# Decayed linear attention layer followed by top-two mixture of eight experts

A Trainium2 kernel in raw Bass, and a series of changes to it. Each change is traced through the code, then its result is given.

The kernel takes eight sequences of 512 tokens through a decayed linear attention and then sends each token to two of eight experts. Each engine runs its own stream of calls, partly unrolled and partly inside `pipelined`, in which the attention of one sequence overlaps the projections of the next and the routing of the one before. `rows` keeps each normalised token as fp16 high and low halves plus four words (token, two weight words, first expert); it is also viewed as `rows_i` and `rows32`, and the gpsimd engine scatters it into `rows_dram`. A second phase reads 39 tiles of 256 rows, runs the expert of each tile and adds the weighted result into `out`. Named semaphores order the engines and the transfers, with thresholds that `Seq` mostly computes from the sequence or tile index, and many buffers alternate by parity.

## The inputs

The reference program's inputs, by name, type and shape:

~~~text
L0_attn_x: float32 [8, 512, 256]
L0_attn_Wq: float32 [256, 256]
L0_attn_Wk: float32 [256, 256]
L0_attn_Wv: float32 [256, 256]
L0_attn_Wo: float32 [256, 256]
L0_attn_norm_w: float32 [256]
L0_ffn_gate_w: float32 [256, 8]
L0_ffn_dense_1_w: float32 [8, 1024, 256]
L0_ffn_dense_1_b: float32 [8, 1024]
L0_ffn_dense_2_w: float32 [8, 256, 512]
L0_ffn_dense_2_b: float32 [8, 256]
~~~

## The kernel

This version passes the check below. Parts that the changes do not touch are left out, as marked.

~~~python
import math
from contextlib import ExitStack
import concourse.bass as bass
from concourse import mybir
ALU = mybir.AluOpType
ACT = mybir.ActivationFunctionType
AX = mybir.AxisListType.X
F32 = mybir.dt.float32
F16 = mybir.dt.float16
I32 = mybir.dt.int32
P = 128
NSEQ, L, D = 8, 512, 256
T = NSEQ * L
C = L // P
KD = D // P
NH = KD
HALF = P // 2
E, FF = 8, 512
FJ = FF // P
RT = 256
SR = RT // P
REGION = T + RT
SPARE = E * REGION
NT = 2 * T // RT + E - 1
ROW = 2 * D + 8
WORDS = ROW // 2
SX = 2.0 ** 11
SW = 2.0 ** 8
SH = 2.0 ** 8
ALPHA, LIMIT = 1.702, 9.0
SILU_MAX = ALPHA * LIMIT / (1 + math.exp(-ALPHA * LIMIT))
EPS_LN, EPS_RMS = 1e-5, 1e-6
WCH = 1024
W1COLS, W2COLS = E * KD * 2 * FF, E * FJ * D
NCH = (W1COLS + W2COLS) // WCH
CPS = NCH // NSEQ
SETUP, ROUTE_A, ROUTE_B, PLAN, WSTEPS = 12, 13, 10, 18, 4
CF = {}
_at = 0
for _name, _n in (("ident", P), ("mask", P), ("base", E), ("tie", E), ("eidx", E), ("tile", NT), ("tile_row", NT),
                  ("half", C), ("ones", E), ("low", 1), ("tok", T // P)):
    CF[_name] = (_at, _at + _n)
    _at += _n
CFN = _at
class Seq:
    def __init__(self, j, c):
        self.j, self.c = j, c
        self.n = 2 * j + c
        self.par = c % 2
        self.half = j + c // 2
    def upto(self, per, count=None):
        return self.n * per + (per if count is None else count)
    def upto_half(self, per):
        return self.half * per + per
def build_kernel(nc, x, wqkv, wo, norm_w, gate_w, we, b1, b2, cf, ch, pad, out):
    rows_dram = nc.dram_tensor("dispatched_rows", (SPARE + REGION, WORDS), I32).ap()
    with ExitStack() as ctx:
        def sb(name, shape, dt=F32):
            return ctx.enter_context(nc.sbuf_tensor(name, shape, dt))
        def sem(name):
            return ctx.enter_context(nc.semaphore(name))
        wes = sb("wes", [P, 2, W1COLS + W2COLS], F16)
        wst = sb("wst", [P, 2, WCH])
        wp = sb("wp", [P, 2, 3, KD, D], F16)
        wos = sb("wos", [P, NH, D])
        nws = sb("nws", [P, NH])
        gws = sb("gws", [P, KD, E])
        b1s = sb("b1s", [P, E * 2 * FJ])
        b2s = sb("b2s", [2, E * D], F16)
        ones2 = sb("ones2", [2, P], F16)
        cfs = sb("cfs", [P, CFN])
        chs = sb("chs", [P, 3 * P], F16)
# ... lines 73 to 102 left out
        gg = sb("gg", [P, NH, C - 1])
        rt = sb("rt", [P, 6, C, E])
        rc = sb("rc", [P, 8, C])
        msel = sb("msel", [P, C, E], F16)
        wsig = sb("wsig", [P, 2, C])
        cnt = sb("cnt", [P, E])
        dest = sb("dest", [P, 2, 2, C], I32)
        plan = sb("plan", [P, 4, E])
        plani = sb("plani", [P, 3, E], I32)
        pt = sb("pt", [P, 4, NT])
        roff = sb("roff", [P, NT], I32)
        etab = sb("etab", [P, NT], I32)
        pads = sb("pads", [P, SR, WORDS], I32)
        meta = sb("meta", [P, 2, SR, 3])
        token = sb("token", [P, 2, SR], I32)
        wrow = sb("wrow", [P, 2, 2, SR])
        ps = ctx.enter_context(nc.psum_tensor("ps", [P, 8, 512], F32))
        def bank(i):
            return ps[:, i, :]
        def bank16(i):
            return ps[:, i, :].bitcast(F16)
        def const(name):
            a, b = CF[name]
            return cfs[:, a:b]
        identh, upper, ones16 = chs[:, 0:P], chs[:, P:2 * P], chs[:, 2 * P:3 * P]
        ident = const("ident")
        names = """x_in0 x_in1 xr_in x2_out small_in wq_in wo_in const_in st_in0 st_in1 pads_in pad_out zero_out
            setup split_high split_low we_scaled we_high we_low
            ln1_stats ln1_mv ln1_var rstd1 xn_ready xh_ready xl_ready t1_done xT_ready kp_done qp_done vp_done
            sig_k dec_ready sig_q v_ready scan_prep scan_done mid_done rmid_done e_done q_done qt_ready re_done kt_ready
            a_done at_ready kt_done kts_ready kv_done sm_ready ot_done ots_ready sq_ready ss_done ssv_ready rms_ready
# ... lines 134 to 136 left out
        S = {n: sem(n) for n in names}
# ... lines 138 to 141 left out
        def flat(t):
            names = " ".join("abcde"[:len(t.shape) - 1])
            return t[:].rearrange(f"p {names} -> p ({names})") if len(t.shape) > 2 else t[:]
        def xTm(i):
            return flat(xT)[:, i.par * 4 * RT:(i.par + 1) * 4 * RT].rearrange("p (q t) -> p q t", t=RT)
        def silu_of(i):
            return flat((kk, qq)[i.par]).rearrange("p (q t) -> p q t", t=RT)
        def value_of(i):
            return flat((ff, at)[i.par]).rearrange("p (q t) -> p q t", t=RT)
        def hhl(i):
            return flat((ots, xn2)[i.par]).bitcast(F16).rearrange("p (a q t) -> p a q t", a=2, t=RT)
        def y_of(i):
            return flat(x2T)[:, i.par * SR * D:(i.par + 1) * SR * D].rearrange("p (s d) -> p s d", d=D)
# ... lines 155 to 157 left out
        def wait(eng, name, value):
            if isinstance(value, int) and value <= 0:
                return
            eng.wait_ge(S[name] if isinstance(name, str) else name, value)
        def wait_apart(eng, *waits):
            for name, v in waits:
                wait(eng, name, v)
                if not isinstance(v, int):
                    eng.sem_inc(S["held"], 1)
        def pipelined(eng, first, last, one):
            assert (last - first + 1) % 2 == 0
            with eng.Fori(0, (last - first + 1) // 2) as j:
                for u in range(2):
                    one(j, first + u)
        @block.sync
        def _(sp):
            sp.dma_start(cfs[:], cf).then_inc(S["const_in"], 16)
            sp.dma_start(xs[:, 0], x_v[:, 0:C]).then_inc(x_in[0], 16)
            sp.dma_start(chs[:], ch).then_inc(S["const_in"], 16)
            sp.dma_start(qt[:].rearrange("p a h l -> p (a h l)")[:, 0:3 * KD * D], wqkv).then_inc(S["wq_in"], 16)
            sp.dma_start(xs[:, 1], x_v[:, C:2 * C]).then_inc(x_in[1], 16)
# ... lines 179 to 181 left out
            sp.dma_start(b1s[:], b1).then_inc(S["small_in"], 16)
            for p in range(2):
                sp.dma_start(vv[p:p + 1].rearrange("p a c d -> p (a c d)"), b2).then_inc(S["small_in"], 16)
            sp.dma_start(pads[:], pad).then_inc(S["pads_in"], 16)
            sp.dma_start(xr[:], x_v[:, 0:C]).then_inc(S["xr_in"], 16)
            sp.wait_ge(S["pads_in"], 16)
            sp.dma_start(rows_dram[SPARE:SPARE + RT, :].rearrange("(s p) n -> p s n", p=P), pads[:]).then_inc(S["pad_out"], 16)
            sp.wait_ge(S["setup"], 1)
            sp.dma_start(out_v[:, T // P:T // P + SR, :], resets[:, 0:SR * D].rearrange("p (s d) -> p s d", d=D)).then_inc(S["zero_out"], 16)
            def weights_in(m, slot):
                wait_apart(sp, ("we_low", m - 1))
                sp.dma_start(wst[:, slot], we[:, bass.ds(m * WCH, WCH)]).then_inc(st_in[slot], 16)
            weights_in(0, 0)
            weights_in(1, 1)
            def one(j, c, load=True, keep=True):
                b = Seq(j, c)
                if load:
                    a = Seq(j, c + 2)
                    wait_apart(sp, ("xl_ready", b.upto(1)),
                                   ("ss_done", b.upto(1, 0)))
                    sp.dma_start(xs[:, a.par], x_v[:, bass.ds(a.n * C, C)]).then_inc(x_in[a.par], 16)
                for q in range(CPS if keep else CPS - 2):
                    weights_in(b.n * CPS + 2 + q, (CPS * c + q) % 2)
                wait_apart(sp, ("x2_ready", b.upto(C)))
                sp.dma_start(out_v[:, bass.ds(b.n * C, C)], xr[:]).then_inc(S["x2_out"], 16)
                if keep:
                    wait_apart(sp, ("x2_out", b.upto(16)), ("xn2_ready", b.upto(C)))
                    a = Seq(j, c + 1)
                    sp.dma_start(xr[:], x_v[:, bass.ds(a.n * C, C)]).then_inc(S["xr_in"], 16)
            one(0, 0)
            pipelined(sp, 1, 4, one)
            one(0, 5)
            one(0, 6, load=False)
            one(0, 7, load=False, keep=False)
            sp.wait_ge(S["plan_done"], PLAN)
            for e in range(E):
                row = sp.value_load(plani[0:1, 2, e:e + 1], min_val=0, max_val=SPARE - RT)
                sp.dma_start(rows_dram[bass.ds(row, RT), :].rearrange("(s p) n -> p s n", p=P), pads[:]).then_inc(S["pad_out"], 16)
            sp.wait_ge(S["pad_out"], 16 * (E + 1))
            for i in range(2):
                sp.wait_ge(disp[i], 16 * 2 * C * NSEQ // 2)
            def tile_in(j, c):
                i = Seq(j, c)
                wait_apart(sp, ("tx_done", i.upto(1, -1)),
                               ("meta_ready", i.upto(2, -2)))
                row = sp.value_load(roff[0:1, bass.ds(i.n, 1)], min_val=0, max_val=SPARE)
                sp.dma_start(rows_i[:, i.par, 0:SR], rows_dram[bass.ds(row, RT), :].rearrange("(s p) n -> p s n", p=P)).then_inc(xg_in[i.par], 16)
            for c in range(3):
                tile_in(0, c)
            pipelined(sp, 3, NT - 1, tile_in)
            sp.wait_ge(S["x2_out"], 16 * NSEQ)
            sp.wait_ge(S["zero_out"], 16)
            sp.wait_ge(S["added"], 32 * NT)
        @block.tensor
        def _(pe):
            def chunk(c):
                return slice(c * P, (c + 1) * P)
            def transposed_x(b):
                wait(pe, "y_done", b.upto(2, -2))
                wait(pe, "x2_ready", b.upto(C, -C))
                for part in range(2):
                    wait(pe, ("xh_ready", "xl_ready")[part], b.upto(1))
                    for k in range(KD):
                        for c in range(C):
                            mm = pe.transpose(bank16(part)[:, k * L + c * P:k * L + (c + 1) * P],
                                              xhl[:, part, c, k * P:(k + 1) * P], identh)
                    mm.then_inc(S["t1_done"], 1)
            def three(o, lhs, rhs):
                terms = [(k, a, c) for k in range(KD) for a, c in ((0, 0), (0, 1), (1, 0))]
                for n, (k, a, c) in enumerate(terms):
                    mm = pe.matmul(o, lhs(a, k), rhs(c, k), start=n == 0, stop=n == len(terms) - 1)
                return mm
            def project_heads(b, which, name):
                for h in range(NH):
                    if which == 1:
                        wait(pe, "v_ready", b.upto(2, h - 1))
                        if h == 0:
                            wait(pe, "xT_ready", b.upto(2))
                    else:
                        wait(pe, "sig_k", b.upto(2 * NH, 2 * h + 2))
                    three(bank(2 + h), lambda a, k: wp[:, a, which, k, h * P:(h + 1) * P],
                          lambda a, k: xT[:, a, k, :]).then_inc(S[name], 1)
            def project_v(b):
                for pair in range(2):
                    wait(pe, "q_done", b.upto(NH, pair + 1))
                    for c in range(2 * pair, 2 * pair + 2):
                        mm = three(bank(2 + pair)[:, c % 2 * D:(c % 2 + 1) * D],
                                   lambda a, k: xT[:, a, k, chunk(c)], lambda a, k: wp[:, a, 2, k, :])
                    mm.then_inc(S["vp_done"], 1)
# ... lines 271 to 280 left out
            def keys(b):
                for h in range(NH):
                    wait(pe, "sq_ready", b.upto(NH, h + 1 - NH))
                    for c in range(C - 1):
                        mm = pe.transpose(bank(6 + h)[:, chunk(c)], kk[:, h, chunk(c)], ident)
                    mm.then_inc(S["kt_done"], 1)
            def states(b):
                wait(pe, "at_ready", b.upto(2 * NH))
                wait(pe, "kts_ready", b.upto(NH))
                wait(pe, "v_ready", b.upto(2))
                for h in range(NH):
                    for c in range(C - 1):
                        mm = pe.matmul(bank(4 + h)[:, chunk(c)], kTs[:, h, c, :], vv[:, b.par, c, h * P:(h + 1) * P],
                                       start=True, stop=True)
                mm.then_inc(S["kv_done"], 1)
# ... lines 296 to 305 left out
            def squares(b):
                wait(pe, "sq_ready", b.upto(NH))
                for c in range(C):
                    for h in range(NH):
                        mm = pe.matmul(bank(4)[:, c:c + 1], xs[:, 1 - b.par].rearrange("p c d -> p (c d)")[:, h * L + c * P:h * L + (c + 1) * P],
                                       const("ones")[:, 0:1], start=h == 0, stop=h == NH - 1)
                mm.then_inc(S["ss_done"], 1)
            def mixed(b):
                wait(pe, "x2T_ready", b.upto(KD, 0))
                for c in range(C):
                    for h in range(NH):
                        mm = pe.matmul(bank(c // 2)[:, c % 2 * D:(c % 2 + 1) * D], ots[:, h, chunk(c)], wos[:, h, :],
                                       start=h == 0, stop=h == NH - 1)
                    if c % 2:
                        mm.then_inc(S["y_done"], 1)
            def transposed_x2(b, last=False):
                wait(pe, "xn2_ready", b.upto(C))
                if not last:
                    wait(pe, "xT_ready", b.upto(2, 6))
                for k in range(KD):
                    for c in range(C):
                        mm = pe.transpose(bank(k)[:, chunk(c)], xn2[:, c, k * P:(k + 1) * P], ident)
                    mm.then_inc(S["x2t_done"], 1)
            def gates(b, last=False):
                wait(pe, "x2T_ready", b.upto(KD))
                if not last:
                    wait(pe, "sm_ready", b.upto(5, 10))
                for c in range(C):
                    for k in range(KD):
                        mm = pe.matmul(bank(5)[:, c * E:(c + 1) * E], x2T[:, k, chunk(c)], gws[:, k, :],
                                       start=k == 0, stop=k == KD - 1)
                mm.then_inc(S["lg_done"], 1)
            def ranks(b):
                wait(pe, "route_a", b.upto(ROUTE_A))
                for c in range(C):
                    for d in range(c + 1):
                        mm = pe.matmul(bank(5)[:, 64 + c * E:64 + (c + 1) * E], upper if d == c else ones16, msel[:, d, :],
                                       start=d == 0, stop=d == c)
                for d in range(C):
                    mm = pe.matmul(bank(5)[:, 128:128 + E], ones16, msel[:, d, :], start=d == 0, stop=d == C - 1)
                mm.then_inc(S["rk_done"], 1)
            def one(j, c, f=True, r=True, b_=True):
                a, b, z = Seq(j, c + 1), Seq(j, c), Seq(j, c - 1)
                if b_:
                    scores(b)
                    keys(b)
                    states(b)
                if f:
                    transposed_x(a)
                if r:
                    transposed_x2(z, last=not f)
                if f:
                    project_heads(a, 1, "kp_done")
                if r:
                    gates(z, last=not b_)
                if f:
                    project_heads(a, 0, "qp_done")
                    project_v(a)
                if r:
                    ranks(z)
                if b_:
                    outputs(b)
                    squares(b)
                    mixed(b)
# ... lines 370 to 380 left out
            def tile_transposed(i):
                wait(pe, xg_in[i.par], i.upto_half(16))
                wait(pe, "xtc_ready", i.upto(1, -1))
                for part in range(2):
                    for k in range(KD):
                        for s in range(SR):
                            mm = pe.transpose(bank16(4 + i.par)[:, (2 * part + k) * RT + s * P:(2 * part + k) * RT + (s + 1) * P],
                                              rows[:, i.par, s, part * D + k * P:part * D + (k + 1) * P], identh)
                mm.then_inc(S["tx_done"], 1)
# ... lines 390 to 400 left out
            def down(i, e):
                pe.wait_ge(S["h_ready"], i.upto(4))
                wait(pe, "y_ready", i.upto(SR, -SR))
                for s in range(SR):
                    o = bank(6 + i.par)[:, s * D:(s + 1) * D]
                    pe.matmul(o, ones2[0:2, :], b2s[0:2, bass.ds(e * D, D)], start=True, stop=False)
                    for j in range(FJ):
                        for a, c in ((0, 0), (1, 0), (0, 1)):
                            rhs = wes[:, c, bass.ds(e * (FJ * D) + (W1COLS + j * D), D)]
                            mm = pe.matmul(o, hhl(i)[:, a, j, s * P:(s + 1) * P], rhs, start=False, stop=j == FJ - 1 and (a, c) == (0, 1))
                mm.then_inc(S["g2_done"], 1)
            def tile(j, c, t=True, u=True, d=True):
                i = Seq(j, c)
                if t:
                    tile_transposed(Seq(j, c + 1))
                if u:
                    up(i, pe.value_load(etab[0:1, bass.ds(i.n, 1)], min_val=0, max_val=E - 1))
                if d:
                    z = Seq(j, c - 1)
                    down(z, pe.value_load(etab[0:1, bass.ds(z.n, 1)], min_val=0, max_val=E - 1))
            tile(0, -1, u=False, d=False)
            tile(0, 0, d=False)
            tile(0, 1)
            pipelined(pe, 2, NT - 2, tile)
            tile(0, NT - 1, t=False)
            tile(0, NT, t=False, u=False)
        @block.scalar
        def _(act):
            act.wait_ge(S["wq_in"], 16)
            act.activation(wq_stage, wq_stage, ACT.Copy, scale=SW).then_inc(S["split_high"], 1)
            act.wait_ge(S["split_high"], 1)
            act.activation(wp[:, 0].rearrange("p q k d -> p (q k d)"), wq_stage, ACT.Copy).then_inc(S["split_high"], 1)
            def split_weights(b, q, slot):
                m = b.n * CPS + q
                act.wait_ge(st_in[slot], (CPS * b.j + (CPS * b.c + q) // 2) * 16 + 16)
                act.activation(wst[:, slot], wst[:, slot], ACT.Copy, scale=SW).then_inc(S["we_scaled"], 1)
                act.wait_ge(S["we_scaled"], m + 1)
                act.activation(wes[:, 0, bass.ds(m * WCH, WCH)], wst[:, slot], ACT.Copy).then_inc(S["we_high"], 1)
            def one(j, c, f=True, r=True, b_=True):
                a, b, z = Seq(j, c + 1), Seq(j, c), Seq(j, c - 1)
# ... lines 441 to 490 left out
                if b_:
                    sq = xs[:, 1 - b.par].rearrange("p c d -> p (c d)")
                    for h in range(NH):
                        act.wait_ge(S["ot_done"], b.upto(NH, h + 1))
                        wait(act, "y_done", b.upto(2, 0))
                        act.activation(ots[:, h], bank(6 + h), ACT.Copy).then_inc(S["ots_ready"], 1)
                        act.activation(sq[:, h * L:(h + 1) * L], bank(6 + h), ACT.Square).then_inc(S["sq_ready"], 1)
                    act.wait_ge(S["xn2_ready"], b.upto(C))
                    wait(act, disp[b.par], b.half * (2 * C * 16))
                    act.activation(rows[:, b.par, :, 0:D], xn2[:], ACT.Copy).then_inc(S["rowhi_ready"], 1)
            act.wait_ge(S["setup"], SETUP)
            one(0, -1, r=False, b_=False)
            one(0, 0, r=False)
            pipelined(act, 1, 6, one)
            one(0, 7, f=False)
            one(0, 8, f=False, b_=False)
            def tile(j, c, t=True, u=True):
                i = Seq(j, c)
                if t:
                    a = Seq(j, c + 1)
                    act.wait_ge(S["tx_done"], a.upto(1))
                    wait(act, "g1_done", a.upto(FJ, -FJ))
                    act.activation(xTm(a), bank16(4 + a.par).rearrange("p (q t) -> p q t", t=RT), ACT.Copy).then_inc(S["xtc_ready"], 1)
                if u:
                    e = act.value_load(etab[0:1, bass.ds(i.n, 1)], min_val=0, max_val=E - 1)
                    wait(act, "h_ready", i.upto(4, -4))
                    for q in range(FJ):
                        act.wait_ge(S["g1_done"], i.upto(FJ, q + 1))
                        act.activation(silu_of(i)[:, q, :], bank(q)[:, 0:RT], ACT.Silu, bias=b1s[:, bass.ds(e * 2 * FJ + q, 1)],
                                       scale=ALPHA / (SX * SW)).then_inc(S["sv_ready"], 1)
                        act.activation(value_of(i)[:, q, :], bank(q)[:, RT:2 * RT], ACT.Identity,
                                       bias=b1s[:, bass.ds(e * 2 * FJ + (FJ + q), 1)],
                                       scale=SH / (ALPHA * SX * SW)).then_inc(S["sv_ready"], 1)
# ... lines 524 to 529 left out
        def _(dve):
            def row_stats(b, src, st_, mv_, stats_sem, mv_sem):
                for c in range(C):
                    dve.bn_stats(st_[:, c, :], src[:, c, :]).then_inc(S[stats_sem], 1)
                wait_apart(dve, (S[stats_sem], b.upto(C)))
                for c in range(C):
                    dve.bn_aggr(mv_[:, c, :], st_[:, c, :]).then_inc(S[mv_sem], 1)
            def stats1(a):
                dve.wait_ge(x_in[a.par], a.upto_half(16))
                row_stats(a, xs[:, a.par], st, mv1, "ln1_stats", "ln1_mv")
            def normalise1(a):
                dve.wait_ge(S["rstd1"], a.upto(1))
                for c in range(C):
                    dve.tensor_scalar(xs[:, a.par, c], xs[:, a.par, c], mv1[:, c, 0:1], rs1[:, c:c + 1], ALU.subtract, ALU.mult)\
                        .then_inc(S["xn_ready"], 1)
            def low1(a):
                dve.wait_ge(S["xh_ready"], a.upto(1))
                wait(dve, "t1_done", a.upto(2, 0))
                dve.tensor_tensor(xhl[:, 1], xs[:, a.par], xhl[:, 0], ALU.subtract).then_inc(S["xl_ready"], 1)
            def decays(a):
                d = ff[:].rearrange("p (g s t) -> p g s t", s=2, t=HALF)
# ... lines 551 to 555 left out
                dve.wait_ge(S["scan_prep"], a.upto(2))
                dve.tensor_tensor_scan(ff[:], ff[:], resets[:], 0.0, ALU.mult, ALU.add).then_inc(S["scan_done"], 1)
                dve.wait_ge(S["scan_done"], a.upto(1))
                dve.tensor_copy(dmid[:], d[:, :, 0, HALF - 1]).then_inc(S["mid_done"], 1)
# ... lines 560 to 589 left out
            def states(b):
                dve.wait_ge(S["kv_done"], b.upto(1))
                kv = ps[:, 4:4 + NH, :]
                g = lambda c: gg[:, :, c:c + 1].broadcast_to((P, NH, P))
                dve.tensor_tensor(sm[:, 0], kv[:, :, 0:P], g(0), ALU.mult).then_inc(S["sm_ready"], 1)
                for c in (1, 2):
                    dve.wait_ge(S["sm_ready"], b.upto(5, 2 * c - 1))
                    dve.tensor_tensor(smt[:], kv[:, :, c * P:(c + 1) * P], sm[:, c - 1], ALU.add).then_inc(S["sm_ready"], 1)
                    dve.wait_ge(S["sm_ready"], b.upto(5, 2 * c))
                    dve.tensor_tensor(sm[:, c], smt[:], g(c), ALU.mult).then_inc(S["sm_ready"], 1)
            def low2(z):
                dve.wait_ge(S["rowhi_ready"], z.upto(1))
                dve.tensor_tensor(rows[:, z.par, :, D:2 * D], xn2[:], rows[:, z.par, :, 0:D], ALU.subtract).then_inc(S["rowlo_ready"], 1)
            def over_experts(v):
                return v.unsqueeze(2).broadcast_to((P, C, E))
            def over_tokens(v):
                return v.unsqueeze(1).broadcast_to((P, C, E))
            def chain(name, z, per):
                k = [0]
                def step(ins, hold=True):
                    ins.then_inc(S[name], 1)
                    k[0] += 1
                    if hold:
                        dve.wait_ge(S[name], z.upto(per, k[0]) if z else k[0])
                    return k[0]
                return step, k
            def route_a(z):
                dve.wait_ge(S["lg_done"], z.upto(1))
                step, k = chain("route_a", z, ROUTE_A)
                logits = bank(5)[:, 0:C * E].rearrange("p (c e) -> p c e", e=E)
                for n, src in ((0, logits), (1, rt[:, 2])):
                    step(dve.tensor_reduce(rc[:, 2 * n], src, AX, ALU.max))
                    step(dve.tensor_tensor(rt[:, 0], src, over_experts(rc[:, 2 * n]), ALU.is_equal))
                    step(dve.tensor_tensor(rt[:, 0], rt[:, 0], over_tokens(const("tie")), ALU.mult))
                    step(dve.tensor_reduce(rc[:, 2 * n + 1], rt[:, 0], AX, ALU.max))
                    step(dve.tensor_tensor(rt[:, 1 + 2 * n], rt[:, 0], over_experts(rc[:, 2 * n + 1]), ALU.is_equal))
                    if n == 0:
                        step(dve.scalar_tensor_tensor(out=rt[:, 2], in0=rt[:, 1], scalar=-3e38, in1=logits, op0=ALU.mult, op1=ALU.add))
                step(dve.tensor_tensor(rc[:, 6], rc[:, 0], rc[:, 2], ALU.subtract), hold=False)
                step(dve.tensor_tensor(msel[:], rt[:, 1], rt[:, 3], ALU.add), hold=False)
                assert k[0] == ROUTE_A
            def route_b(z):
                dve.wait_ge(S["rk_done"], z.upto(1))
                step, k = chain("route_b", z, ROUTE_B)
                rank = bank(5)[:, 64:64 + C * E].rearrange("p (c e) -> p c e", e=E)
                step(dve.tensor_tensor(rt[:, 4], rank, over_tokens(cnt[:]), ALU.add))
                step(dve.tensor_tensor(cnt[:], cnt[:], bank(5)[:, 128:128 + E], ALU.add))
                for n in range(2):
                    step(dve.tensor_tensor(rt[:, 5], rt[:, 4], rt[:, 1 + 2 * n], ALU.mult))
                    step(dve.tensor_reduce(rc[:, 4 + n], rt[:, 5], AX, ALU.add))
                step(dve.tensor_copy(dest[:, z.par], rc[:, 4:6]), hold=False)
                dve.wait_ge(S["wsig_ready"], z.upto(2))
                words = rows32[:, z.par]
                step(dve.tensor_scalar(words[:, :, D + 3], rc[:, 1], -1.0, float(E), ALU.mult, ALU.add), hold=False)
                step(dve.tensor_scalar(words[:, :, D + 1], wsig[:, 1], 1 / (SH * SW), None, ALU.mult))
                step(dve.scalar_tensor_tensor(out=words[:, :, D + 2], in0=wsig[:, 0], scalar=1 / (SH * SW), in1=words[:, :, D + 1],
                                              op0=ALU.mult, op1=ALU.subtract), hold=False)
                assert k[0] == ROUTE_B
            def residual(b):
                dve.wait_ge(S["rms_ready"], b.upto(1))
                dve.wait_ge(S["xr_in"], b.upto(16))
                for c in range(C):
                    if c % 2 == 0:
                        dve.wait_ge(S["y_done"], b.upto(2, c // 2 + 1))
                    dve.scalar_tensor_tensor(out=xr[:, c], in0=bank(c // 2)[:, c % 2 * D:(c % 2 + 1) * D], scalar=rms[:, c:c + 1],
                                             in1=xr[:, c], op0=ALU.mult, op1=ALU.add).then_inc(S["x2_ready"], 1)
                dve.wait_ge(S["x2_ready"], b.upto(C))
                row_stats(b, xr, st2, mv2, "ln2_stats", "ln2_mv")
            def normalise2(b):
                dve.wait_ge(S["rstd2"], b.upto(1))
                wait(dve, "x2t_done", b.upto(KD, 0))
                for c in range(C):
                    dve.tensor_scalar(xn2[:, c], xr[:, c], mv2[:, c, 0:1], rs2[:, c:c + 1], ALU.subtract, ALU.mult)\
                        .then_inc(S["xn2_ready"], 1)
            def one(j, c, f=True, r=True, b_=True, s=True):
                a, b, z = Seq(j, c + 1), Seq(j, c), Seq(j, c - 1)
                if b_:
                    masks(b)
                if r:
                    low2(z)
                if f:
                    normalise1(a)
                if b_:
                    states(b)
                if f:
                    low1(a)
                if r:
                    route_a(z)
                if f:
                    decays(a)
                    keys_queries(a)
                if r:
                    route_b(z)
                if b_:
                    dve.wait_ge(S["ss_done"], b.upto(1))
                    dve.tensor_scalar(ssv[:], bank(4)[:, 0:C], 1 / D, EPS_RMS, ALU.mult, ALU.add).then_inc(S["ssv_ready"], 1)
                    residual(b)
                if s:
                    stats1(Seq(j, c + 2))
                if b_:
                    normalise2(b)
# ... lines 691 to 713 left out
            dve.tensor_tensor(wp[:, 1].rearrange("p q k d -> p (q k d)"), wq_stage, wp[:, 0].rearrange("p q k d -> p (q k d)"),
                              ALU.subtract).then_inc(S["split_low"], 1)
            one(0, -1, r=False, b_=False)
            one(0, 0, r=False)
# ... lines 718 to 745 left out
            assert k[0] == PLAN
            def tile(j, c, u=True, d=True):
                i, z = Seq(j, c), Seq(j, c - 1)
                if u:
                    h = flat(xs)[:, 0:FJ * RT]
                    v, g = (t(i).rearrange("p q t -> p (q t)") for t in (value_of, silu_of))
                    hi, lo = (hhl(i)[:, n].rearrange("p q t -> p (q t)") for n in range(2))
                    dve.wait_ge(S["sv_ready"], i.upto(2 * FJ))
                    dve.tensor_scalar(v, v, (LIMIT + 1) * SH / ALPHA, (1 - LIMIT) * SH / ALPHA, ALU.min, ALU.max).then_inc(S["h_ready"], 1)
                    dve.wait_ge(S["h_ready"], i.upto(4, 1))
                    dve.scalar_tensor_tensor(out=h, in0=g, scalar=SILU_MAX, in1=v, op0=ALU.min, op1=ALU.mult).then_inc(S["h_ready"], 1)
                    dve.wait_ge(S["h_ready"], i.upto(4, 2))
                    wait(dve, "g2_done", i.upto(1, -1))
                    dve.tensor_copy(hi, h).then_inc(S["h_ready"], 1)
                    dve.wait_ge(S["h_ready"], i.upto(4, 3))
                    dve.tensor_tensor(lo, h, hi, ALU.subtract).then_inc(S["h_ready"], 1)
                if d:
                    dve.wait_ge(S["g2_done"], z.upto(1))
                    dve.wait_ge(S["w_ready"], z.upto(WSTEPS))
                    wait(dve, "added", z.upto(32, -32))
                    for s in range(SR):
                        dve.tensor_scalar(y_of(z)[:, s], bank(6 + z.par)[:, s * D:(s + 1) * D], wrow[:, z.par, 1, s:s + 1], None,
                                          ALU.mult).then_inc(S["y_ready"], 1)
            tile(0, 0, d=False)
            tile(0, 1)
            pipelined(dve, 2, NT - 2, tile)
            tile(0, NT - 1)
            tile(0, NT, u=False)
        @block.gpsimd
        def _(pool):
            pool.wait_ge(S["const_in"], 32)
            def rstd(b, mv_, var_sem, out_, out_sem, mv_sem):
                wait_apart(pool, (S[mv_sem], b.upto(C)))
                pool.tensor_scalar(pw[:, 0], mv_[:, :, 1], EPS_LN, None, ALU.add).then_inc(S[var_sem], 1)
                pool.wait_ge(S[var_sem], b.upto(2, 1))
                pool.tensor_tensor(pw[:, 1], pw[:, 0], const("half"), ALU.pow).then_inc(S[var_sem], 1)
                wait_apart(pool, (S[var_sem], b.upto(2)))
                pool.tensor_scalar(out_[:], pw[:, 1], SX, None, ALU.mult).then_inc(S[out_sem], 1)
            def one(j, c, r=True, b_=True, s=True):
                b, z = Seq(j, c), Seq(j, c - 1)
                if b_:
                    for q in range(CPS):
                        m, slot = b.n * CPS + q, (CPS * c + q) % 2
                        pool.wait_ge(S["we_high"], m + 1)
                        pool.tensor_tensor(wes[:, 1, bass.ds(m * WCH, WCH)], wst[:, slot], wes[:, 0, bass.ds(m * WCH, WCH)],
                                           ALU.subtract).then_inc(S["we_low"], 1)
                if r:
                    wait_apart(pool, (disp[z.par], z.half * (2 * C * 16)))
                    at_ = CF["tok"][0]
                    pool.tensor_copy(rows_i[:, z.par, :, D], cfs[:].bitcast(I32)[:, bass.ds(z.n * C + at_, C)]).then_inc(S["tok_ready"], 1)
                if b_:
                    pool.wait_ge(S["ssv_ready"], b.upto(1))
                    pool.tensor_tensor(rms[:], ssv[:], const("half"), ALU.pow).then_inc(S["rms_ready"], 1)
                    rstd(b, mv2, "ln2_var", rs2, "rstd2", "ln2_mv")
                if s:
                    rstd(Seq(j, c + 2), mv1, "ln1_var", rs1, "rstd1", "ln1_mv")
                if r:
                    wait_apart(pool, ("route_b", z.upto(ROUTE_B)), ("rowlo_ready", z.upto(1)), ("tok_ready", z.upto(1)))
                    for c_ in range(C):
                        for n in range(2):
                            pool.indirect_dma_start(rows_dram, bass.IndirectOffsetOnAxis(ap=dest[:, z.par, n, c_:c_ + 1], axis=0),
                                                    rows_i[:, z.par, c_, :], None).then_inc(disp[z.par], 16)
            rstd(Seq(0, 0), mv1, "ln1_var", rs1, "rstd1", "ln1_mv")
            one(0, -1, r=False, b_=False)
            one(0, 0, r=False)
            pipelined(pool, 1, 4, one)
            one(0, 5)
            one(0, 6, s=False)
            one(0, 7, s=False)
            one(0, 8, b_=False, s=False)
            pool.wait_ge(S["plan_done"], PLAN)
            pool.wait_ge(S["x2_out"], 16 * NSEQ)
            pool.wait_ge(S["zero_out"], 16)
            def tile(j, c, u=True, d=True):
                i, z = Seq(j, c), Seq(j, c - 1)
                if u:
                    wait_apart(pool, (xg_in[i.par], i.upto_half(16)),
                                     ("added", i.upto(32, -32)))
                    m = meta[:, i.par]
                    pool.tensor_copy(token[:, i.par], rows_i[:, i.par, 0:SR, D]).then_inc(S["meta_ready"], 1)
                    pool.tensor_copy(m, rows32[:, i.par, 0:SR, D + 1:D + 4]).then_inc(S["meta_ready"], 1)
                    pool.wait_ge(S["meta_ready"], i.upto(2))
                    ef = pt[:, 0, bass.ds(i.n, 1)].broadcast_to((P, SR))
                    same, w = wrow[:, i.par, 0], wrow[:, i.par, 1]
                    pool.tensor_tensor(same, m[:, :, 2], ef, ALU.subtract).then_inc(S["w_ready"], 1)
                    wait_apart(pool, ("w_ready", i.upto(WSTEPS, 1)))
                    pool.tensor_scalar(same, same, 0.0, None, ALU.is_equal).then_inc(S["w_ready"], 1)
                    pool.wait_ge(S["w_ready"], i.upto(WSTEPS, 2))
                    pool.tensor_tensor(w, same, m[:, :, 1], ALU.mult).then_inc(S["w_ready"], 1)
                    pool.wait_ge(S["w_ready"], i.upto(WSTEPS, 3))
                    pool.tensor_tensor(w, w, m[:, :, 0], ALU.add).then_inc(S["w_ready"], 1)
                if d:
                    wait_apart(pool, ("y_ready", z.upto(SR)),
                                     ("added", z.upto(32, 0)))
                    for s in range(SR):
                        pool.indirect_dma_start(out, bass.IndirectOffsetOnAxis(ap=token[:, z.par, s:s + 1], axis=0),
                                                y_of(z)[:, s], None, compute_op=ALU.add).then_inc(S["added"], 16)
            tile(0, 0, d=False)
            tile(0, 1)
            pipelined(pool, 2, NT - 2, tile)
            tile(0, NT - 1)
            tile(0, NT, u=False)
def constants():
    import numpy as np
    cf = np.zeros((P, CFN), np.float32)
    p = np.arange(P)
    def put(name, v):
        a, b = CF[name]
        cf[:, a:b] = v
    put("ident", np.eye(P))
    put("mask", p[:, None] <= p[None, :])
    put("base", np.arange(E) * REGION)
    put("tie", E - np.arange(E))
    put("eidx", np.arange(E))
    put("tile", np.arange(NT))
    put("tile_row", np.arange(NT) * RT - SPARE)
    put("half", -0.5)
    put("ones", 1.0)
    put("low", -1.0 * (p[:, None] == 1))
    a, b = CF["tok"]
    cf[:, a:b].view(np.int32)[:] = np.arange(T // P)[None, :] * P + p[:, None]
    ch = np.concatenate([np.eye(P), p[:, None] < p[None, :], np.ones((P, P))], 1).astype(np.float16)
    words = np.zeros((P, SR, WORDS), np.int32)
    words[:, :, D] = T + np.arange(SR)[None, :] * P + p[:, None]
    words[:, :, D + 3] = np.float32(-1.0).view(np.int32)
    return cf, ch, words
def kernel(L0_attn_x, L0_attn_Wq, L0_attn_Wk, L0_attn_Wv, L0_attn_Wo, L0_attn_norm_w, L0_ffn_gate_w,
           L0_ffn_dense_1_w, L0_ffn_dense_1_b, L0_ffn_dense_2_w, L0_ffn_dense_2_b):
    import numpy as np
    import concourse.bacc as bacc
    from concourse.bass_utils import run_bass_kernel_spmd
    def halves(w):
        return np.asarray(w).T.reshape(KD, P, D).transpose(1, 0, 2)
    x = np.ascontiguousarray(np.asarray(L0_attn_x).reshape(T, D))
    wqkv = np.stack([halves(w) for w in (L0_attn_Wq, L0_attn_Wk, L0_attn_Wv)], 1).reshape(P, 3 * KD * D)
    wo = np.ascontiguousarray(halves(L0_attn_Wo))
    norm_w = np.ascontiguousarray(np.asarray(L0_attn_norm_w).reshape(NH, P).T)
    gate_w = np.ascontiguousarray(np.asarray(L0_ffn_gate_w).reshape(KD, P, E).transpose(1, 0, 2))
    w1 = np.asarray(L0_ffn_dense_1_w).reshape(E, FF, 2, KD, P).transpose(4, 0, 3, 2, 1).reshape(P, W1COLS)
    w2 = np.asarray(L0_ffn_dense_2_w).reshape(E, D, FJ, P).transpose(3, 0, 2, 1).reshape(P, W2COLS)
    we = np.concatenate([w1, w2], 1)
    b1 = np.ascontiguousarray(np.asarray(L0_ffn_dense_1_b).reshape(E, FJ, P, 2).transpose(2, 0, 3, 1).reshape(P, E * 2 * FJ))
    b2 = np.ascontiguousarray(np.asarray(L0_ffn_dense_2_b).reshape(1, E * D))
    cf, ch, pad = constants()
    arrays = dict(x=x, wqkv=wqkv, wo=wo, norm_w=norm_w, gate_w=gate_w, we=we, b1=b1, b2=b2, cf=cf, ch=ch, pad=pad)
    nc = bacc.Bacc("TRN2", target_bir_lowering=False, num_devices=1)
    args = [nc.dram_tensor(n, a.shape, mybir.dt.from_np(a.dtype), kind="ExternalInput").ap() for n, a in arrays.items()]
    args.append(nc.dram_tensor("out", (T + RT, D), F32, kind="ExternalOutput").ap())
    build_kernel(nc, *args)
    got = run_bass_kernel_spmd(nc, [arrays], core_ids=[0]).results[0]["out"]
    return got[0:T].reshape(NSEQ, L, D)
~~~

## The check

Each version is built for the chip and then run in the instruction-level simulator with its race detector on. The run must end, and the outputs must be finite and agree with the reference within bounds. A version can fail by a data race (a PSUM bank conflict among them), a semaphore race, a deadlock, NaN or inf, wrong values, a read of memory that it has not written, or a refusal by the build. The simulator fills memory that was never written with NaN and refuses most reads of bytes that still belong to an earlier tile.

## Change 1, to the kernel above

~~~diff
--- before.py
+++ after.py
@@ -420,8 +420,9 @@
                     down(z, pe.value_load(etab[0:1, bass.ds(z.n, 1)], min_val=0, max_val=E - 1))
             tile(0, -1, u=False, d=False)
             tile(0, 0, d=False)
-            tile(0, 1)
-            pipelined(pe, 2, NT - 2, tile)
+            for c in range(1, 4):
+                tile(0, c)
+            pipelined(pe, 4, NT - 2, tile)
             tile(0, NT - 1, t=False)
             tile(0, NT, t=False, u=False)
         @block.scalar
@@ -501,7 +502,9 @@
             act.wait_ge(S["setup"], SETUP)
             one(0, -1, r=False, b_=False)
             one(0, 0, r=False)
-            pipelined(act, 1, 6, one)
+            one(0, 1)
+            one(0, 2)
+            pipelined(act, 3, 6, one)
             one(0, 7, f=False)
             one(0, 8, f=False, b_=False)
             def tile(j, c, t=True, u=True):
@@ -767,8 +770,9 @@
                         dve.tensor_scalar(y_of(z)[:, s], bank(6 + z.par)[:, s * D:(s + 1) * D], wrow[:, z.par, 1, s:s + 1], None,
                                           ALU.mult).then_inc(S["y_ready"], 1)
             tile(0, 0, d=False)
-            tile(0, 1)
-            pipelined(dve, 2, NT - 2, tile)
+            for c in range(1, 4):
+                tile(0, c)
+            pipelined(dve, 4, NT - 2, tile)
             tile(0, NT - 1)
             tile(0, NT, u=False)
         @block.gpsimd
@@ -804,7 +808,7 @@
                     for c_ in range(C):
                         for n in range(2):
                             pool.indirect_dma_start(rows_dram, bass.IndirectOffsetOnAxis(ap=dest[:, z.par, n, c_:c_ + 1], axis=0),
-                                                    rows_i[:, z.par, c_, :], None).then_inc(disp[z.par], 16)
+                                                    rows[:, z.par, c_, :], None).then_inc(disp[z.par], 16)
             rstd(Seq(0, 0), mv1, "ln1_var", rs1, "rstd1", "ln1_mv")
             one(0, -1, r=False, b_=False)
             one(0, 0, r=False)
~~~

The change runs the first iterations of several tensor, scalar and vector loops outside `pipelined`, and passes `rows` instead of `rows_i` as the source of the scatter into `rows_dram`. Two things are to be checked: whether the peeled calls and remaining loops still visit each index once with its parity, and whether the scatter from `rows` to `rows_dram` agrees in element type and row length.

`NT` is 2 × 4096 / 256 + 7 = 39. On the tensor and vector engines `tile` runs for 1, 2 and 3, then `pipelined` covers 4 to 37: 34 indices, an even number, in 17 trips. On the scalar engine 1 and 2 are followed by 3 to 6 in two trips. `n = 2 * j + c` and `c % 2` give each index once with its parity, so the loops hold.

`rows[:, z.par, c_, :]` has `ROW` = 520 fp16 elements; a row of `rows_dram` has `WORDS` = 260 `I32` elements. The byte lengths agree, the types do not, and the Trainium skill, "DMA: Bandwidth & Descriptors", has a GpSimd DMA cast between differing types. 520 elements become 520 words, so a write aimed at row d also covers row d + 1.

`route_b` forms `dest` from `rank` plus `cnt`, so tokens that follow each other within an expert own adjacent rows. Two partitions of one DMA then write the same bytes of `dispatched_rows` from different engines, and no wait stands between them. The cast also destroys the packed words, but tiles read those only after `disp`, so the overlap comes first.

Verdict: it fails with a data race.

Result: the version failed with a data race.

~~~text
RaceCondition: Single-core race (core 0)
WRITE(dispatched_rows) without proper synchronization with prior op WRITE(dispatched_rows) that updates None to 16, but this WRITE only waited on None >= 0. Both are SDMA packets (numbered per (queue, engine) ring, over the whole run, in the order their producers registered them): prior is packet #3 on SWDGE queue 0 (qPoolDynamic) engine 1; current is packet #2 on SWDGE queue 0 (qPoolDynamic) engine 2: different SDMA engines of one queue, and nothing but a waited semaphore orders packets across engines. Remedy: wait the earlier DMA's semaphore before issuing the later one, or keep every packet [cut]
[cut]
~~~

## Change 2, to the kernel above

~~~diff
--- before.py
+++ after.py
@@ -420,8 +420,9 @@
                     down(z, pe.value_load(etab[0:1, bass.ds(z.n, 1)], min_val=0, max_val=E - 1))
             tile(0, -1, u=False, d=False)
             tile(0, 0, d=False)
-            tile(0, 1)
-            pipelined(pe, 2, NT - 2, tile)
+            for c in range(1, 4):
+                tile(0, c)
+            pipelined(pe, 4, NT - 2, tile)
             tile(0, NT - 1, t=False)
             tile(0, NT, t=False, u=False)
         @block.scalar
@@ -501,7 +502,9 @@
             act.wait_ge(S["setup"], SETUP)
             one(0, -1, r=False, b_=False)
             one(0, 0, r=False)
-            pipelined(act, 1, 6, one)
+            one(0, 1)
+            one(0, 2)
+            pipelined(act, 3, 6, one)
             one(0, 7, f=False)
             one(0, 8, f=False, b_=False)
             def tile(j, c, t=True, u=True):
@@ -767,8 +770,9 @@
                         dve.tensor_scalar(y_of(z)[:, s], bank(6 + z.par)[:, s * D:(s + 1) * D], wrow[:, z.par, 1, s:s + 1], None,
                                           ALU.mult).then_inc(S["y_ready"], 1)
             tile(0, 0, d=False)
-            tile(0, 1)
-            pipelined(dve, 2, NT - 2, tile)
+            for c in range(1, 4):
+                tile(0, c)
+            pipelined(dve, 4, NT - 2, tile)
             tile(0, NT - 1)
             tile(0, NT, u=False)
         @block.gpsimd
@@ -790,7 +794,7 @@
                         pool.tensor_tensor(wes[:, 1, bass.ds(m * WCH, WCH)], wst[:, slot], wes[:, 0, bass.ds(m * WCH, WCH)],
                                            ALU.subtract).then_inc(S["we_low"], 1)
                 if r:
-                    wait_apart(pool, (disp[z.par], z.half * (2 * C * 16)))
+                    wait_apart(pool, ("rowhi_ready", z.upto(1)))
                     at_ = CF["tok"][0]
                     pool.tensor_copy(rows_i[:, z.par, :, D], cfs[:].bitcast(I32)[:, bass.ds(z.n * C + at_, C)]).then_inc(S["tok_ready"], 1)
                 if b_:
@@ -831,9 +835,9 @@
                     wait_apart(pool, ("w_ready", i.upto(WSTEPS, 1)))
                     pool.tensor_scalar(same, same, 0.0, None, ALU.is_equal).then_inc(S["w_ready"], 1)
                     pool.wait_ge(S["w_ready"], i.upto(WSTEPS, 2))
-                    pool.tensor_tensor(w, same, m[:, :, 1], ALU.mult).then_inc(S["w_ready"], 1)
+                    pool.tensor_tensor(w, same, m[:, :, 2], ALU.mult).then_inc(S["w_ready"], 1)
                     pool.wait_ge(S["w_ready"], i.upto(WSTEPS, 3))
-                    pool.tensor_tensor(w, w, m[:, :, 0], ALU.add).then_inc(S["w_ready"], 1)
+                    pool.tensor_tensor(w, w, m[:, :, 1], ALU.add).then_inc(S["w_ready"], 1)
                 if d:
                     wait_apart(pool, ("y_ready", z.upto(SR)),
                                      ("added", z.upto(32, 0)))
~~~

The change peels iterations from several loops, makes the token `tensor_copy` wait on `rowhi_ready` instead of `disp`, and shifts two column indices of `m` in the weight computation. Two things are to be checked: whether `rowhi_ready` implies that earlier scatters have finished reading `rows_i[:, z.par]`, and whether columns 1 and 2 of `m` hold the values that `w` needs.

The scalar engine raises `rowhi_ready` when its copy into `rows[:, b.par, :, 0:D]` completes, and ahead of that copy stands `wait(act, disp[b.par], b.half * (2 * C * 16))`. A sequence issues 8 scatters of 16, which is 128, and `b.half` earlier sequences share the parity. `z.upto(1)` therefore covers every earlier scatter from this half. The peeled loops cover 4 to 37 and 3 to 6, both even in number. This place holds.

`m` is copied from words `D + 1` to `D + 3`. `route_b` writes `wsig[:, 1]` / 65536 into the first, the difference of the two weights / 65536 into the second, and `E` minus `rc[:, 1]`, the first expert's number, into the third. The weight needed is `same` times column 1 plus column 0.

The changed lines form `same` times column 2 plus column 1. For a first choice of expert 7 that is about 7 where at most 1/65536 belongs; for a second choice the difference stands in for the weight. `y_of(z)` is scaled by this `w` and added into `out`, so the values are wrong by orders of magnitude.

Verdict: it gives wrong values.

Result: the version gave wrong values.

~~~text
output 0 (8, 512, 256): relative error 2.018e+05 (under 2e-2 is asked for); farthest at (4, 20, 220): -2041899.5 for -3.06978702545166
~~~

## Change 3, to the kernel above

~~~diff
--- before.py
+++ after.py
@@ -775,11 +775,11 @@
         def _(pool):
             pool.wait_ge(S["const_in"], 32)
             def rstd(b, mv_, var_sem, out_, out_sem, mv_sem):
-                wait_apart(pool, (S[mv_sem], b.upto(C)))
+                pool.wait_ge(S[mv_sem], b.upto(C))
                 pool.tensor_scalar(pw[:, 0], mv_[:, :, 1], EPS_LN, None, ALU.add).then_inc(S[var_sem], 1)
                 pool.wait_ge(S[var_sem], b.upto(2, 1))
                 pool.tensor_tensor(pw[:, 1], pw[:, 0], const("half"), ALU.pow).then_inc(S[var_sem], 1)
-                wait_apart(pool, (S[var_sem], b.upto(2)))
+                pool.wait_ge(S[var_sem], b.upto(2))
                 pool.tensor_scalar(out_[:], pw[:, 1], SX, None, ALU.mult).then_inc(S[out_sem], 1)
             def one(j, c, r=True, b_=True, s=True):
                 b, z = Seq(j, c), Seq(j, c - 1)
@@ -790,7 +790,7 @@
                         pool.tensor_tensor(wes[:, 1, bass.ds(m * WCH, WCH)], wst[:, slot], wes[:, 0, bass.ds(m * WCH, WCH)],
                                            ALU.subtract).then_inc(S["we_low"], 1)
                 if r:
-                    wait_apart(pool, (disp[z.par], z.half * (2 * C * 16)))
+                    wait(pool, disp[z.par], z.half * (2 * C * 16))
                     at_ = CF["tok"][0]
                     pool.tensor_copy(rows_i[:, z.par, :, D], cfs[:].bitcast(I32)[:, bass.ds(z.n * C + at_, C)]).then_inc(S["tok_ready"], 1)
                 if b_:
~~~

The change replaces `wait_apart` with plain waits in `rstd` and before the token `tensor_copy` on the gpsimd engine, dropping the `held` increments there. Two things are to be checked: whether each wait with a loop-dependent value still takes full effect without a `held` increment after it, and whether the `disp[z.par]` wait keeps its threshold in both peeled and looped calls.

`wait_apart` calls `wait`, which calls `eng.wait_ge` with the same semaphore and value, and only afterwards, where the value is not a plain int, increments `held`. The increment adds no condition to the instruction behind it. In `rstd` the thresholds are 4n + 4, 2n + 1 and 2n + 2, all above zero, so the skip in `wait` for values up to zero never applied there. Each of the three waits has its own compute instruction after it: the `EPS_LN` addition, the power, and the multiplication by `SX`. The one before the token copy is followed by `pool.tensor_copy`. Every changed wait therefore still gates the instruction that reads or overwrites the buffer.

The `disp` line keeps `z.half * (2 * C * 16)`. In `pipelined(pool, 1, 4, one)` the previous sequence is `Seq(j, 0)` or `Seq(j, 1)`, so the threshold is 128j: 0 for sequences 0 and 1, 128 for 2 and 3. The peeled calls 5 to 8 give 256, 256, 384 and 384. Each sequence issues 8 scatters of 16, so these are the full counts of the earlier sequences of that parity, and the token column is free when it is written.

Verdict: it passes the check.

Result: the version passed the check.

## Change 4, to the kernel above

~~~diff
--- before.py
+++ after.py
@@ -790,7 +790,7 @@
                         pool.tensor_tensor(wes[:, 1, bass.ds(m * WCH, WCH)], wst[:, slot], wes[:, 0, bass.ds(m * WCH, WCH)],
                                            ALU.subtract).then_inc(S["we_low"], 1)
                 if r:
-                    wait_apart(pool, (disp[z.par], z.half * (2 * C * 16)))
+                    wait_apart(pool, ("rowhi_ready", z.upto(1)))
                     at_ = CF["tok"][0]
                     pool.tensor_copy(rows_i[:, z.par, :, D], cfs[:].bitcast(I32)[:, bass.ds(z.n * C + at_, C)]).then_inc(S["tok_ready"], 1)
                 if b_:
~~~

The change makes the gpsimd engine wait on `rowhi_ready` instead of `disp[z.par]` before it writes the token column of `rows_i`. Two things are to be checked: whether `rowhi_ready` at `z.upto(1)` implies that the earlier scatters from `rows_i[:, z.par]` have completed, and whether the scalar engine can reach that count without anything the gpsimd engine issues after this wait.

`rowhi_ready` rises once per sequence, when the scalar copy into `rows[:, b.par, :, 0:D]` completes. Ahead of that copy stands `wait(act, disp[b.par], b.half * (2 * C * 16))`: 8 scatters of 16 for each earlier sequence of the parity, so 128 for sequence 2 and 384 for sequence 6. Scatters of z itself cannot fill this count, since they wait for `rowlo_ready`, which follows the copy. The value z.n + 1 thus implies that all earlier scatters from this half have landed. The token goes to word `D`, halves 512 and 513; the copy writes halves 0 to 255.

The copy for z needs `xn2_ready`, raised by `normalise2` at the end of vector call z. That call uses `rms_ready` and `rstd2` of z, which gpsimd gives in its own call z, and `rstd1` of z + 1, given in call z - 1. The `disp` count needs scatters of z - 2, issued in call z - 1. The new wait stands in call z + 1, behind the `we_low` steps that the weight loads of sync calls up to z + 1 wait for. What follows it, `rms_ready` and `rstd2` of z + 1, `rstd1` of z + 3 and the scatters of z, serves vector calls from z + 1 on and the scalar copy of z + 2. No circle closes.

Verdict: it passes the check.

Result: the version passed the check.
